# Reordered weight-combination pipeline with partly double-buffered quadrant tiles, and weight quantisation packed into fewer up-projection steps of block 0

A Trainium2 kernel in raw Bass for eight cores, reviewed for correctness before it was run.

## The reference

~~~python
import numpy as np
import jax
import jax.numpy as jnp
def _softmax(x, axis=-1):
    return jax.nn.softmax(x, axis=axis)
def _gelu(x):
    return jax.nn.gelu(x, approximate=True)
def _silu(x):
    return jax.nn.silu(x)
def _sigmoid(x):
    return jax.nn.sigmoid(x)
def _layernorm(x, axis=-1, eps=1e-5):
    m = jnp.mean(x, axis=axis, keepdims=True)
    v = jnp.var(x, axis=axis, keepdims=True)
    return (x - m) / jnp.sqrt(v + eps)
def _scatter_add(tgt, idx, src, axis=0):
    return tgt.at[idx].add(src)
def _segment_sum(src, seg, n):
    return jax.ops.segment_sum(src, seg, n)
kernel_name = 'mk_recurrent_d1_jaxref_2048_cbf732'
def setup_inputs(seed: int = 0):
    np.random.seed(seed)
    _w = jnp.asarray
    def _L0_attn_setup():
        import jax, jax.numpy as jnp
        import numpy as np
        D_MODEL = 2048
        NHEAD = 16
        LN_EPS = 1e-05
        key = jax.random.key(seed)
        ks = jax.random.split(key, 6)
        scale = 1.0 / np.sqrt(D_MODEL)
        return {'x': jax.random.normal(ks[0], (4, 4096, D_MODEL), dtype=jnp.float32), 'Wq': jax.random.normal(ks[1], (D_MODEL, D_MODEL), dtype=jnp.float32) * scale, 'Wv': jax.random.normal(ks[2], (D_MODEL, D_MODEL), dtype=jnp.float32) * scale, 'Wg': jax.random.normal(ks[3], (D_MODEL, D_MODEL), dtype=jnp.float32) * scale, 'Wo': jax.random.normal(ks[4], (D_MODEL, D_MODEL), dtype=jnp.float32) * scale, 'beta': jnp.full((NHEAD,), -0.2, dtype=jnp.float32), 'ln_g': jnp.ones((D_MODEL,), dtype=jnp.float32), 'ln_b': jnp.zeros((D_MODEL,), dtype=jnp.float32)}
    _L0_attn_in = _L0_attn_setup()
    def _L0_ffn_setup():
        import jax, jax.numpy as jnp
        import numpy as np
        DIM = 2048
        INNER = 4 * DIM
        EPS = 1e-05
        def simple_rms_norm(x):
            d = x.shape[-1]
            n = jnp.linalg.norm(x, axis=-1, keepdims=True)
            return x / jnp.maximum(n, 1e-12) * jnp.sqrt(jnp.asarray(d, x.dtype))
        def activation_quant(x):
            scale = 127.0 / jnp.clip(jnp.max(jnp.abs(x), axis=-1, keepdims=True), EPS)
            return jnp.clip(jnp.round(x * scale), -128, 127) / scale
        def weight_quant(w):
            scale = 1.0 / jnp.clip(jnp.mean(jnp.abs(w)), EPS)
            return jnp.clip(jnp.round(w * scale), -1, 1) / scale
        def ste(x, q):
            return x + jax.lax.stop_gradient(q - x)
        def bitlinear158(x, w):
            xn = simple_rms_norm(x)
            xq = ste(xn, activation_quant(xn))
            wq = ste(w, weight_quant(w))
            return jnp.einsum('bsi,oi->bso', xq, wq)
        key = jax.random.key(seed)
        k1, k2, k3 = jax.random.split(key, 3)
        x = jax.random.normal(k1, (4, 2048, DIM), dtype=jnp.float32)
        w1 = jax.random.normal(k2, (INNER, DIM), dtype=jnp.float32) * DIM ** (-0.5)
        w2 = jax.random.normal(k3, (DIM, INNER), dtype=jnp.float32) * INNER ** (-0.5)
        return {'x': x, 'w1': w1, 'w2': w2}
    _L0_ffn_in = _L0_ffn_setup()
    _d = {
        "L0_attn_x": _L0_attn_in["x"],
        "L0_attn_Wq": _L0_attn_in["Wq"],
        "L0_attn_Wv": _L0_attn_in["Wv"],
        "L0_attn_Wg": _L0_attn_in["Wg"],
        "L0_attn_Wo": _L0_attn_in["Wo"],
        "L0_attn_beta": _L0_attn_in["beta"],
        "L0_attn_ln_g": _L0_attn_in["ln_g"],
        "L0_attn_ln_b": _L0_attn_in["ln_b"],
        "L0_ffn_w1": _L0_ffn_in["w1"],
        "L0_ffn_w2": _L0_ffn_in["w2"],
    }
    _x0 = _d["L0_attn_x"]
    _d["L0_attn_x"] = jax.random.normal(jax.random.fold_in(jax.random.key(seed), 1), (2, 16384, 2048), dtype=_x0.dtype)
    del _x0
    return _d
def reference(L0_attn_x, L0_attn_Wq, L0_attn_Wv, L0_attn_Wg, L0_attn_Wo, L0_attn_beta, L0_attn_ln_g, L0_attn_ln_b, L0_ffn_w1, L0_ffn_w2):
    def _L0_attn_ref(x, Wq, Wv, Wg, Wo, beta, ln_g, ln_b):
        import jax, jax.numpy as jnp
        import numpy as np
        D_MODEL = 2048
        NHEAD = 16
        LN_EPS = 1e-05
        B, S, D = x.shape
        H = NHEAD
        Dh = D // H
        q = (x @ Wq).reshape(B, S, H, Dh)
        v = (x @ Wv).reshape(B, S, H, Dh)
        lam = jax.nn.sigmoid(beta)[None, :, None]
        v_t = jnp.moveaxis(v, 1, 0)
        def step(prev, vt):
            new = lam * prev + vt
            return (new, new)
        _, rest = jax.lax.scan(step, v_t[0], v_t[1:])
        states = jnp.concatenate([v_t[:1], rest], axis=0)
        states = jnp.moveaxis(states, 0, 1)
        y = (q * states).reshape(B, S, D)
        mu = jnp.mean(y, axis=-1, keepdims=True)
        var = jnp.var(y, axis=-1, keepdims=True)
        y = (y - mu) * jax.lax.rsqrt(var + LN_EPS) * ln_g + ln_b
        gate = jax.nn.silu(x @ Wg)
        y = y * gate
        return y @ Wo
    def _L0_ffn_ref(x, w1, w2):
        import jax, jax.numpy as jnp
        import numpy as np
        DIM = 2048
        INNER = 4 * DIM
        EPS = 1e-05
        def simple_rms_norm(x):
            d = x.shape[-1]
            n = jnp.linalg.norm(x, axis=-1, keepdims=True)
            return x / jnp.maximum(n, 1e-12) * jnp.sqrt(jnp.asarray(d, x.dtype))
        def activation_quant(x):
            scale = 127.0 / jnp.clip(jnp.max(jnp.abs(x), axis=-1, keepdims=True), EPS)
            return jnp.clip(jnp.round(x * scale), -128, 127) / scale
        def weight_quant(w):
            scale = 1.0 / jnp.clip(jnp.mean(jnp.abs(w)), EPS)
            return jnp.clip(jnp.round(w * scale), -1, 1) / scale
        def ste(x, q):
            return x + jax.lax.stop_gradient(q - x)
        def bitlinear158(x, w):
            xn = simple_rms_norm(x)
            xq = ste(xn, activation_quant(xn))
            wq = ste(w, weight_quant(w))
            return jnp.einsum('bsi,oi->bso', xq, wq)
        h = jax.nn.gelu(bitlinear158(x, w1), approximate=False)
        h = jax.nn.gelu(h, approximate=False)
        return bitlinear158(h, w2)
    x = L0_attn_x
    xn = _layernorm(x, axis=-1)
    s = _L0_attn_ref(xn, L0_attn_Wq, L0_attn_Wv, L0_attn_Wg, L0_attn_Wo, L0_attn_beta, L0_attn_ln_g, L0_attn_ln_b)
    g = _silu(_L0_ffn_ref(xn, L0_ffn_w1, L0_ffn_w2))
    x = x + s * g
    return x
~~~

## The kernel before

This version passed the check below.

Parts that the change does not touch are left out, as marked.

~~~python
import numpy as np
import ml_dtypes
import concourse.bass as bass
import concourse.mybir as mybir
from concourse.bass_utils import run_bass_kernel_spmd
from contextlib import ExitStack
F32 = mybir.dt.float32
BF16 = mybir.dt.bfloat16
FP8 = mybir.dt.float8e4
I32 = mybir.dt.int32
AF = mybir.ActivationFunctionType
ALU = mybir.AluOpType
AX = mybir.AxisListType
D = 2048
INNER = 8192
NCORE = 8
TOK = 4096
PREF = 12288
NPT = PREF // 128
NT = 512
LN_EPS = 1e-5
SQD = 45.254833995939045
SQI = 90.50966799187809
Q, GV, GG, GO = 0, 1, 2, 3
ABS_SHARE = {0: 24, 1: 90, 2: 100, 3: 42}
QUANT_SHARE = {0: 36, 1: 20, 2: 20, 3: 32, 4: 20}
EARLY = 8
NE = EARLY // 2
SPLIT = 5
EARLY_AT = (0, 4, 10)
HR = 64 + EARLY
class Tally:
# ... lines 33 to 41 left out
    def at(self, *name):
        return self.table.get(name, 1)
def share(total, s, steps=64):
    return range(total * s // steps, total * (s + 1) // steps)
ABS_BASE = {0: 0, 1: 24, 2: 114, 3: 214}
QUANT_BASE = {0: 0, 1: 36, 2: 56, 3: 76, 4: 108}
def abs_share(st, s):
    if st == 0:
        return [ABS_BASE[0] + g for g in share(ABS_SHARE[0], s - 48, 16)] if s >= 48 else []
    return [ABS_BASE[st] + g for g in share(ABS_SHARE[st], s)]
PREF_HOME = [0, 1, 2, 3, 0, 1, 2, 3, 0, 1, 2, 4, 0, 1, 2, 4, 0, 1, 4, 0, 1, 4, 0, 1]
def slot_step(k):
# ... lines 54 to 63 left out
def quant_steps(st, s):
    if st == Q:
        return share(QUANT_SHARE[Q], s, 56) if s < 56 else []
    return share(QUANT_SHARE[st], s)
def ring_attn(hf, st, c):
    return 64 * hf + 16 * st + c
# ... lines 70 to 72 left out
    if k >= NE:
        return 192 + 88 * (b - 1) + k
    return 160 + k if b == 1 else 224 + 88 * (b - 2) + k
def ring_down(b, r):
    if b == 0:
        return 160 + NE + r
    return 224 + 88 * (b - 1) + (NE if b < 7 else 0) + r
PASSES = ("M2", "M5", "M4", "M3", "M1", "M6", "M7")
COMBO = {"M2": 0, "M5": 1, "M1": 2, "M6": 3, "M7": 4}
T_PAIR = {2: ((1, 0), (0, 0), -1), 3: ((0, 1), (1, 1), -1), 4: ((0, 0), (1, 1), 1),
          5: ((0, 0), (0, 1), 1), 6: ((1, 0), (1, 1), 1)}
W_PAIR = ((2, 3, 1), (0, 1, 1), (0, 3, 1), (2, 0, -1), (1, 3, -1))
QUADRANT = ((1, 0), (0, 1), (1, 1), (0, 0))
def half_of(n):
    return ((n, 0), (n, 1), (n - 32, 0), (n - 96, 1))[n // 32]
def quad_tile(qd, t):
    a, pz = divmod(qd, 2)
    return 8 * (pz + 2 * (t // 2)) + a + 4 * (t % 2)
QUADS = ((0,), (1, 2), (3, 4), (5,))
def q_row_step(blk):
    return 37 if blk == 1 else 12
def q_step(blk, k):
    return 39 + k * 21 // 15 if blk == 1 else 14 + k * 43 // 15
def combo_at(ic):
    for qd, first in ((6, 8), (7, 24)):
# ... lines 98 to 112 left out
def _program(nc, tables):
    def dt(name, shape, dtyp, kind):
        return nc.dram_tensor(name, shape, dtyp, kind=kind).ap()
# ... lines 116 to 132 left out
    with ExitStack() as ctx:
# ... lines 134 to 137 left out
        OX, OY, ORING, OZ = 0, 65536, 131072, 147456
        OXT, OROW, OMACC, OBG, OQST, OP, OSM = 163840, 172032, 176128, 178176, 194560, 198656, 206848
# ... lines 140 to 154 left out
        xsq = [at(f"xsq{i}", 512, F32, OQST + 2048 * i) for i in range(2)]
        qst = [at(f"qst{i}", 2048, FP8, OQST + 2048 * i) for i in range(2)]
        junk = at("junk", 2048, BF16, OP)
        zb = at("zb", 2048, BF16, OP + 4096)
# ... lines 159 to 162 left out
        sst = [at(f"sst{i}", 2048, BF16, OP + 4096 * i) for i in range(2)]
        wf = [at(f"wf{i}", 4096, FP8, ORING + 4096 * i) for i in range(4)]
        xq = [at(f"xq{i}", 8192, BF16, OX + 16384 * i) for i in range(2)]
        ut = [at(f"ut{i}", 512, F32, OX + 32768 + 2048 * i) for i in range(2)]
# ... lines 167 to 169 left out
        vt = [at(f"vt{i}", 512, F32, OX + 49152 + 2048 * i) for i in range(2)]
        sg = [at(f"sg{i}", 512, F32, OX + 53248 + 2048 * i) for i in range(2)]
        sin = [at(f"sin{i}", 512, BF16, OX + 57344 + 1024 * i) for i in range(4)]
        e1b = [at(f"e1b{i}", 512, F32, OX + 61440 + 2048 * i) for i in range(2)]
        hx = at("hx", 4096, BF16, OBG)
        qh = [at(f"qh{i}", 256, I32, OX + 45056 + 1024 * i) for i in range(4)]
        m2 = [at(f"m2{i}", 2048, F32, OX + 16384 * i) for i in range(2)]
        m5 = [at(f"m5{i}", 2048, F32, OX + 16384 * i + 8192) for i in range(2)]
        c11 = at("c11", 2048, F32, OXT)
        tops = at("tops", 4096, BF16, OBG + 8192)
        sg4 = [at(f"sg4{i}", 512, F32, OX + 53248 + 2048 * i if i < 2 else OQST + 2048 * (i - 2)) for i in range(4)]
        tin = [at(f"tin{i}", 4096, FP8, OX + 4096 * i) for i in range(4)]
        cout = [at(f"cout{i}", 4096, FP8, o) for i, o in enumerate((OBG + 8192, OBG + 12288, OQST, OZ))]
        alb = at("alb", 512, F32, OZ + 4096)
        e2b = at("e2b", 512, F32, OZ + 6144)
        hmax = [at(f"hmax{i}", 512, F32, OZ + 8192 + 2048 * i) for i in range(2)]
        hsum = [at(f"hsum{i}", 512, F32, OZ + 12288 + 2048 * i) for i in range(2)]
        xres = [at(f"xres{i}", 512, F32, OP + 2048 * i) for i in range(4)]
        def small(name, width, dtyp=F32):
            size = {F32: 4, BF16: 2}[dtyp]
            t = at(name, width, dtyp, OSM + spot[0])
            spot[0] += (width * size + 31) // 32 * 32
            return t
        ident = small("identsb", 128)
        ones = small("ones", 128)
# ... lines 195 to 205 left out
        MEAN = small("MEAN", 32)
        VAR = small("VAR", 32)
        RS = small("RS", 32)
        AQ = small("AQ", 32)
# ... lines 210 to 222 left out
        BASE = [small(f"BASE{i}", 64, BF16) for i in range(2)]
# ... lines 224 to 228 left out
        ps = [ctx.enter_context(nc.psum_tensor(f"ps{i}", [128, 512], F32)) for i in range(8)]
        def tally(name):
            return Tally(ctx.enter_context(nc.semaphore(name)), tables.setdefault(name, {}))
        T = tally("t_done")
        V = tally("v_done")
        S = tally("s_done")
        CL = tally("consts_loaded")
        XS = [tally(f"x_loaded{i}") for i in range(4)]
        XT = [tally(f"xt_loaded{i}") for i in range(4)]
        XP = [tally(f"xq_loaded{i}") for i in range(4)]
        P = tally("p_done")
        PF = [[tally(f"pref_loaded{h}{j}") for j in range(4)] for h in range(5)]
        BG = [tally(f"bg_loaded{i}") for i in range(4)]
        RG = [tally(f"ring_loaded{i}") for i in range(4)]
        RF = [tally(f"wq_loaded{i}") for i in range(4)]
        QS = [tally(f"quant_stored{i}") for i in range(2)]
        SS = [tally(f"s_stored{i}") for i in range(2)]
        XR = [tally(f"res_loaded{i}") for i in range(4)]
        SI = [tally(f"s_loaded{i}") for i in range(4)]
        OS = [tally(f"out_stored{i}") for i in range(4)]
        CI = [tally(f"quad_loaded{i}") for i in range(4)]
        CS = [tally(f"combo_stored{i}") for i in range(4)]
        def xn_at(c, n):
            return xn[:, 2048 * c + 512 * n:2048 * c + 512 * n + 512]
        def y_at(c, n):
            return y[:, 2048 * c + 512 * n:2048 * c + 512 * n + 512]
        def tok(t, n):
            return t[:, 512 * n:512 * n + 512]
        def h_at(b, ic):
            i = (64 * b + ic) % HR
            return y[:, 512 * i:512 * i + 512] if i < 64 else hx[:, 512 * (i - 64):512 * (i - 64) + 512]
        def up_bank(blk, ic):
            return ic % 4 if ic >= EARLY and blk < 2 else 4 + ic % 4
        def t_at(t):
            return tops[:, 256 * (t % 16):256 * (t % 16) + 256]
        def unit(dram, blk, u):
            hi, th = QUADRANT[u // 4]
            oc = 8 * hi + 2 * (u % 4)
            return dram[blk, oc:oc + 2, :, 256 * th:256 * th + 256].rearrange("o p t -> p o t")
        def two(ap):
            return ap.rearrange("p (o t) -> p o t", o=2)
        def e2_half(th):
            return e2b[:, 256 * th:256 * th + 256].rearrange("p (o t) -> p o t", o=1).broadcast_to([128, 2, 256])
        def bg_src(g):
            i, hh = g // 2, g % 2
            if i < 64:
                return w1_d[i, :, 1024 * hh:1024 * hh + 1024]
            return w2_d[(i - 64) // 2, :, 2048 * (i % 2) + 1024 * hh:2048 * (i % 2) + 1024 * hh + 1024]
        def quant_dst(j):
            dst = wq1_d if j < 64 else wq2_d
            return dst[(j % 64) // 2, :, 2048 * (j % 2):2048 * (j % 2) + 2048]
        def macc_of(n):
# ... lines 281 to 288 left out
        def sync(b):
            def load_x(n, m):
                i = 4 * n + m
                if n == 4 and m < 2:
                    b.wait_ge(V.sem, V.at("yg", 0, 63))
                elif i >= 4:
                    b.wait_ge(V.sem, V.at("xst", i - 4 if i < 6 else i - 2))
                r = 512 * n + 128 * m
# ... lines 297 to 320 left out
            def store_quant(j):
                b.wait_ge(V.sem, V.at("quant", j))
                b.dma_start(out=quant_dst(j), in_=qst[j % 2][:, :]).then_inc(QS[j % 2].sem, QS[j % 2].up("q", j, k=16))
            def load_pair(j):
                if j >= 2:
                    store_quant(j - 2)
# ... lines 327 to 333 left out
            for n in range(4):
                for c in range(16):
                    load_xt(n, c)
                    if n < 3 and c in (1, 2, 5, 8):
                        load_x(n + 1, (1, 2, 5, 8).index(c))
            for s in range(48, 64):
                for g in abs_share(0, s):
                    load_bg(g, g)
            for st in (GV, GG, GO):
                for s in range(64):
                    for g in abs_share(st, s):
                        load_bg(g, g)
                    if st == GO:
# ... lines 347 to 349 left out
                        for n, c in o0_chunks(s):
                            if (n, c) < (7, 12):
                                load_xt(n + (c + 4) // 16, (c + 4) % 16)
                            if n < 7 and c in (1, 2, 5, 8):
                                load_x(n + 1, (1, 2, 5, 8).index(c))
            for st in range(4):
                for s in range(64):
                    for j in quant_steps(st, s):
                        load_pair(QUANT_BASE[st] + j)
                    if st == GO and s % 2 == 1:
                        load_xq(s // 32, (s // 2) % 16)
            b.wait_ge(QS[0].sem, QS[0].at("q", 62))
            b.wait_ge(QS[1].sem, QS[1].at("q", 63))
            def load_ring(r, src):
                b.wait_ge(T.sem, T.at("blk", r - 4))
                b.dma_start(out=wf[r % 4][:, :], in_=src).then_inc(RF[r % 4].sem, RF[r % 4].up("w", r, k=16))
            for blk in range(8):
                for k in range(0 if blk == 0 else NE, 32):
                    load_ring(ring_up(blk, k), wq1_d[k])
                    if blk == 0 and k >= 3:
                        for j in share(QUANT_SHARE[4], k - 3, 32):
                            load_pair(QUANT_BASE[4] + j)
                if blk == 0:
                    for k in range(29, 32):
                        for j in share(QUANT_SHARE[4], k, 32):
                            load_pair(QUANT_BASE[4] + j)
                    store_quant(126)
                    store_quant(127)
                if blk < 7:
                    for k in range(NE):
                        load_ring(ring_up(blk + 1, k), wq1_d[k])
                if blk == 0:
                    for i in range(2):
                        b.wait_ge(QS[i].sem, QS[i].at("q", 126 + i))
                if blk == 0:
                    for r in range(32):
                        load_ring(ring_down(0, r), wq2_d[r])
                for r in range(56 if blk else 0):
                    m, qd = PASSES[r // 8], r % 8
                    if m in COMBO:
                        if blk == 1:
                            i = (5 * qd + COMBO[m]) % 4
                            b.wait_ge(CS[i].sem, CS[i].at("c", qd, COMBO[m]))
                        load_ring(ring_down(blk, r), wqs_d[COMBO[m], qd])
                    else:
                        load_ring(ring_down(blk, r), wq2_d[quad_tile(qd, 3 if m == "M4" else 0)])
            for i in range(4):
                b.wait_ge(OS[i].sem, OS[i].at("o", 7, 12 + i))
        def pool(b):
            def load_w(hf, st, c):
                r = ring_attn(hf, st, c)
                if r >= 4:
                    b.wait_ge(T.sem, T.at("blk", r - 4))
                b.dma_start(out=wr[r % 4][:, :], in_=W_d[st][c]).then_inc(RG[r % 4].sem, RG[r % 4].up("w", r, k=16))
            def load_pref(g):
                old = home_before(g)
                if old >= 0:
                    b.wait_ge(T.sem, T.at("pz", old))
                elif PREF_HOME[g] == 4:
                    b.wait_ge(V.sem, V.at("xst", 15))
                for i in range(4 * g, 4 * g + 4):
# ... lines 411 to 418 left out
            def add_sum(hf, s):
# ... lines 420 to 423 left out
                else:
                    b.wait_ge(P.sem, P.at("sumy", hf, s - 4))
                    b.tensor_tensor(tok(sumy, n), tok(sumy, n), y_at(c, n), ALU.add).then_inc(P.sem, P.up("sumy", hf, s))
            def add_square(hf, s):
                c, n = divmod(s, 4)
                b.wait_ge(S.sem, S.at("ysq", hf, s))
                if s >= 8:
                    b.wait_ge(P.sem, P.at("sumq", hf, s - 4))
                b.tensor_tensor(tok(sumq, n), tok(sumq, n), sqt[s % 2][:, :], ALU.add).then_inc(P.sem, P.up("sumq", hf, s))
            b.wait_ge(XS[3].sem, XS[3].at("x", 3))
            load_pref(0)
# ... lines 435 to 473 left out
                i = 128 + 16 * blk + c
                b.wait_ge(V.sem, V.at("xqi", i - 4))
                b.wait_ge(S.sem, S.at("xq", i - 4))
                b.dma_start(out=xt[i % 4][:, :], in_=xT_d[blk, c]).then_inc(XP[i % 4].sem, XP[i % 4].up("xt", i, k=16))
            def add_h(ic):
                b.wait_ge(S.sem, S.at("hsq", ic))
                if ic == 0:
                    b.tensor_copy(hsum[0][:, :], hsq[ic % 2][:, :]).then_inc(P.sem, P.up("hsum", ic))
                else:
                    b.wait_ge(P.sem, P.at("hsum", ic - 1))
                    b.tensor_tensor(hsum[0][:, :], hsum[0][:, :], hsq[ic % 2][:, :], ALU.add
                                    ).then_inc(P.sem, P.up("hsum", ic))
            def load_quad(qd):
                for t in range(4):
                    if qd == 0:
                        b.wait_ge(T.sem, T.at("up", 0, 63))
                        for i in range(2):
                            b.wait_ge(QS[i].sem, QS[i].at("q", 126 + i))
                    else:
                        b.wait_ge(V.sem, V.at("combo", qd - 1, 4))
                    b.dma_start(out=tin[t][:, :], in_=wq2_d[quad_tile(qd, t)]).then_inc(CI[t].sem, CI[t].up("t", qd, k=16))
            def store_combo(qd, i):
                k = (5 * qd + i) % 4
                b.wait_ge(V.sem, V.at("combo", qd, i))
                b.dma_start(out=wqs_d[i, qd], in_=cout[k][:, :]).then_inc(CS[k].sem, CS[k].up("c", qd, i, k=16))
            def load_units(blk, x):
                for j in range(4):
                    u = 4 * x + j
                    b.wait_ge(OS[j].sem, OS[j].n)
                    b.dma_start(out=two(xres[j][:, :]), in_=unit(xT_d, blk, u)).then_inc(XR[j].sem, XR[j].up("x", blk, u, k=16))
                    hi, th = QUADRANT[x]
                    oc, t0 = 8 * hi + 2 * j, 512 * (blk % 4) + 256 * th
                    b.dma_start(out=two(sin[j][:, :]), in_=s_d[blk // 4, oc:oc + 2, :, t0:t0 + 256].rearrange("o p t -> p o t")
                                ).then_inc(SI[j].sem, SI[j].up("s", blk, u, k=16))
            def finish(blk, u):
                j = u % 4
                t = sg4[j if blk else j % 2]
# ... lines 511 to 514 left out
                b.wait_ge(P.sem, P.at("gs", blk, u))
                b.tensor_tensor(xres[j][:, :], xres[j][:, :], t[:, :], ALU.add).then_inc(P.sem, P.up("fin", blk, u))
            def store_unit(blk, u):
                j = u % 4
                b.wait_ge(P.sem, P.at("fin", blk, u))
                b.dma_start(out=unit(out_d, blk, u), in_=two(xres[j][:, :])).then_inc(OS[j].sem, OS[j].up("o", blk, u, k=16))
            def load_next(blk, ic):
                if 0 <= ic - q_row_step(blk) + 3 < 4:
                    load_xq(blk + 1, ic - q_row_step(blk) + 3)
                for k in range(12):
                    if q_step(blk, k) + 1 == ic:
                        load_xq(blk + 1, k + 4)
            for ic in range(64):
                add_h(ic)
            load_quad(0)
            for pz in range(4):
                for j in range(4):
                    oc = 4 * pz + j
                    if pz > 0:
                        b.wait_ge(OS[j].sem, OS[j].n)
                    b.dma_start(out=xres[j][:, :], in_=xT_d[0, oc]).then_inc(XR[j].sem, XR[j].up("x", 0, oc, k=16))
                    b.dma_start(out=sin[j][:, :], in_=s_d[0, oc, :, 0:512]).then_inc(SI[j].sem, SI[j].up("s", 0, oc, k=16))
                for qd in QUADS[pz]:
                    for i in range(5):
                        store_combo(qd, i)
                    load_quad(qd + 1)
                for j in range(4):
                    oc = 4 * pz + j
                    finish(0, oc)
                    b.wait_ge(P.sem, P.at("fin", 0, oc))
                    b.dma_start(out=out_d[0, oc], in_=xres[j][:, :]).then_inc(OS[j].sem, OS[j].up("o", 0, oc, k=16))
            for blk in range(1, 8):
                for ic in range(EARLY, 64):
                    if blk == 1:
                        qd, pieces = combo_at(ic)
                        for piece in pieces:
                            if piece % 4 == 3:
                                store_combo(qd, piece // 4)
                            if (qd, piece) == (6, 19):
                                load_quad(7)
                    if blk < 7:
                        load_next(blk, ic)
                for x in range(4):
                    load_units(blk, x)
                    for j in range(4):
                        finish(blk, 4 * x + j)
                        store_unit(blk, 4 * x + j)
        def vector(b):
            def own():
                b.wait_ge(V.sem, V.n)
            b.memset(ones[:, :], 1.0).then_inc(V.sem, V.up())
            b.memset(cons[:, 0:1], LN_EPS).then_inc(V.sem, V.up())
# ... lines 567 to 602 left out
            def x_chunk(n, c):
# ... lines 604 to 606 left out
                own()
                b.tensor_tensor(t[:, :], t[:, :], meanb[:, :], ALU.subtract).then_inc(V.sem, V.up("xc", i))
                if c > 0:
                    x_max(n, c - 1)
                if c == 15:
                    x_max(n, c)
            def refine(f):
# ... lines 614 to 617 left out
                own()
                b.scalar_tensor_tensor(f[:, 8:16], f[:, 8:16], 0.5, f[:, 16:24], ALU.mult, ALU.add).then_inc(V.sem, V.up())
            def x_final(n, bank):
                cc = slice(4 * n, 4 * n + 4)
                b.wait_ge(T.sem, T.at("mtr", n))
                own()
                b.reduce_max(fx[:, 0:4], ps[bank][:, :].rearrange("p (m f) -> p m f", m=4), AX.X
                             ).then_inc(V.sem, V.up("xmx", n))
                b.tensor_tensor(fx[:, 4:8], RS[:, cc], RS[:, cc], ALU.mult).then_inc(V.sem, V.up())
                own()
                b.scalar_tensor_tensor(fx[:, 4:8], VAR[:, cc], float(D), fx[:, 4:8], ALU.mult, ALU.mult
# ... lines 629 to 639 left out
                own()
                b.tensor_tensor(fx[:, 20:24], fx[:, 8:12], RS[:, cc], ALU.mult).then_inc(V.sem, V.up())
                own()
                b.tensor_tensor(fx[:, 20:24], fx[:, 20:24], fx[:, 16:20], ALU.mult).then_inc(V.sem, V.up())
# ... lines 644 to 646 left out
                b.reciprocal(fx[:, 0:4], fx[:, 20:24]).then_inc(V.sem, V.up())
                b.tensor_scalar(E1[:, cc], fx[:, 20:24], 1.0 / 127.0, None, ALU.mult).then_inc(V.sem, V.up())
                own()
                b.scalar_tensor_tensor(fx[:, 0:4], fx[:, 16:20], 127.0, fx[:, 0:4], ALU.mult, ALU.mult
                                       ).then_inc(V.sem, V.up())
                own()
                b.tensor_tensor(AQ[:, cc], fx[:, 0:4], RS[:, cc], ALU.mult).then_inc(V.sem, V.up("xfin", n))
            def pref_expc(g):
                p = g % 2
# ... lines 656 to 673 left out
            def pref_var(g):
# ... lines 675 to 680 left out
                own()
                b.tensor_tensor(pvar[p][:, 2:4], ptm[:, 2:4], ptm[:, 0:2], ALU.subtract).then_inc(V.sem, V.up("pvar", g))
            def pref_bias(g):
                b.wait_ge(S.sem, S.at("pln", g))
# ... lines 685 to 703 left out
            def q_chunk(blk, c):
                i = 128 + 16 * blk + c
                X = XT[i % 4] if blk < 2 else XP[i % 4]
                b.wait_ge(X.sem, X.at("xt", i))
                own()
                b.tensor_tensor(xt[i % 4][:, :], xt[i % 4][:, :], meanb[:, :], ALU.subtract).then_inc(V.sem, V.up())
                own()
                b.tensor_tensor(xti[i % 4][:, :], xt[i % 4][:, :], rsb[:, :], ALU.mult).then_inc(V.sem, V.up("xqi", i))
# ... lines 712 to 749 left out
            def quant_pair(j):
                for hh in range(2):
                    g = 256 + 2 * j + hh
                    b.wait_ge(S.sem, S.at("qs", g))
                    if hh == 0 and j >= 2:
                        b.wait_ge(QS[j % 2].sem, QS[j % 2].at("q", j - 2))
                    b.tensor_scalar(qst[j % 2][:, 1024 * hh:1024 * hh + 1024], bgi[g % 4][:, :], 1.0, -1.0,
                                    ALU.min, ALU.max, saturate=False).then_inc(V.sem, V.up("qf", g))
                V.mark("quant", j)
            def quant_share(st, s, n=64):
                for j in (quant_steps(st, s) if n == 64 else share(QUANT_SHARE[st], s, n)):
                    quant_pair(QUANT_BASE[st] + j)
            for hf in range(2):
# ... lines 763 to 779 left out
                for s, (c, n) in enumerate(steps(hf, GV)):
# ... lines 781 to 789 left out
                    b.tensor_tensor_scan(St[s % 2][:, :], lam[:, c:c + 1].broadcast_to([128, 512]), ps[s % 4][:, :],
                                         carry[:, c:c + 1] if n == 0 else St[(s - 1) % 2][:, 511:512],
                                         ALU.mult, ALU.add).then_inc(V.sem, V.up("scan", hf, s))
                    b.wait_ge(V.sem, V.at("scan", hf, s))
                    b.tensor_tensor(y_at(c, n), St[s % 2][:, :], y_at(c, n), ALU.mult).then_inc(V.sem, V.up("y", hf, s))
# ... lines 795 to 804 left out
                for n in range(4):
# ... lines 806 to 809 left out
                    b.scalar_tensor_tensor(tok(sumq, n), ps[4 + n][:, :], 1.0 / D, nrmt[n % 2][:, :],
                                           ALU.mult, ALU.subtract).then_inc(V.sem, V.up())
                    own()
                    b.tensor_scalar(tok(sumq, n), tok(sumq, n), 0.0, None, ALU.max).then_inc(V.sem, V.up("yvar", hf, n))
                def gated(s):
# ... lines 815 to 817 left out
                    b.scalar_tensor_tensor(y_at(c1, n1), nrmt[s % 2][:, :], lnb[:, c1:c1 + 1], gate[s % 4][:, :],
                                           ALU.add, ALU.mult).then_inc(V.sem, V.up("yg", hf, s))
                for s, (c, n) in enumerate(steps(hf, GG)):
                    own()
# ... lines 822 to 863 left out
            def up_stats(blk, ic):
# ... lines 865 to 873 left out
                if blk > 0 and ic == 0:
                    b.tensor_copy(hsum[p][:, :], hsq[i % 2][:, :]).then_inc(V.sem, V.up("acc", blk, ic))
                elif blk > 0:
                    b.tensor_tensor(hsum[p][:, :], hsum[p][:, :], hsq[i % 2][:, :], ALU.add
                                    ).then_inc(V.sem, V.up("acc", blk, ic))
            def down_evac(blk, pz):
                def scale(j):
                    b.wait_ge(T.sem, T.at("down", blk, pz))
                    if 4 * pz + j >= 2:
                        b.wait_ge(S.sem, S.at("silu", blk, 4 * pz + j - 2))
                    own()
                    b.tensor_tensor(vt[j % 2][:, :], ps[4 * (pz % 2) + j][:, :], e2b[:, :], ALU.mult
                                    ).then_inc(V.sem, V.up("v", blk, 4 * pz + j))
                for j in range(4):
                    scale(j)
            def combo(qd, piece):
                i, q = divmod(piece, 4)
                k = (5 * qd + i) % 4
                ta, tb, sign = W_PAIR[i]
                cc = slice(1024 * q, 1024 * q + 1024)
                if i == 0 and q == 0:
                    for t in range(4):
                        b.wait_ge(CI[t].sem, CI[t].at("t", qd))
                if q == 0:
                    if 5 * qd + i >= 4:
                        b.wait_ge(CS[k].sem, CS[k].at("c", (5 * qd + i - 4) // 5, (5 * qd + i - 4) % 5))
                    elif qd + i == 0:
                        for h in range(2):
                            b.wait_ge(QS[h].sem, QS[h].at("q", 126 + h))
                b.tensor_tensor(cout[k][:, cc], tin[ta][:, cc], tin[tb][:, cc], ALU.add if sign > 0 else ALU.subtract,
                                saturate=False).then_inc(V.sem, V.up("combo", qd, i))
            def q_half(blk, n):
                kc, th = half_of(n)
                if n >= 4:
                    b.wait_ge(S.sem, S.at("hq", blk, n - 4))
                b.tensor_tensor(qh[n % 4][:, :], h_at(blk, kc)[:, 256 * th:256 * th + 256], alb[:, 256 * th:256 * th + 256],
                                ALU.mult).then_inc(V.sem, V.up("qi", blk, n))
            def t_ops(blk, p, k0, k1):
                (ha, ta, sign), (hb, tb) = (T_PAIR[p][0] + (T_PAIR[p][2],)), T_PAIR[p][1]
                for kc in range(k0, k1):
                    t = 32 * (p - 2) + kc
                    b.wait_ge(S.sem, S.at("hq", blk, {2: 64 + kc, 3: 96 + kc}.get(p, 127)))
                    if t >= 16:
                        p0, a0 = 2 + (t - 16) // 32, (t - 16) % 32 // 8
                        b.wait_ge(T.sem, T.at("blk", ring_down(blk, 8 * p0 + 2 * a0 + 1)))
                    b.tensor_tensor(t_at(t), h_at(blk, 32 * ha + kc)[:, 256 * ta:256 * ta + 256],
                                    h_at(blk, 32 * hb + kc)[:, 256 * tb:256 * tb + 256],
                                    ALU.add if sign > 0 else ALU.subtract).then_inc(V.sem, V.up("t", blk, p, kc))
            def part(t, i):
                return t[:, 512 * i:512 * i + 512]
            def out_unit(blk, u, x, y):
                if u >= 2:
                    b.wait_ge(S.sem, S.at("silu", blk, u - 2))
                else:
                    b.wait_ge(S.sem, S.at("silu", blk - 1, 14 + u))
                b.tensor_tensor(vt[u % 2][:, :], x, y, ALU.add).then_inc(V.sem, V.up("sum", blk, u))
                b.wait_ge(V.sem, V.at("sum", blk, u))
                b.tensor_tensor(two(vt[u % 2][:, :]), two(vt[u % 2][:, :]), e2_half(QUADRANT[u // 4][1]), ALU.mult
                                ).then_inc(V.sem, V.up("v", blk, u))
            def down_fast(blk):
                d, e = m2[blk % 2], m5[blk % 2]
                for n in range(96):
                    if blk < 7 and n in EARLY_AT:
                        ic = SPLIT + EARLY_AT.index(n)
                        up_scale(blk + 1, ic)
                        up_stats(blk + 1, ic - 2)
# ... lines 940 to 944 left out
                if blk == 1:
                    for k in range(4):
                        b.wait_ge(CS[k].sem, CS[k].n)
                t_ops(blk, 2, 0, 16)
                for n in range(96, 104):
# ... lines 950 to 959 left out
                for i in range(4):
                    b.tensor_tensor(part(c11, i), ps[i][:, :], part(e, i), ALU.subtract).then_inc(V.sem, V.up())
                    out_unit(blk, i, ps[i][:, :], part(d, i))
                V.mark("c21", blk)
# ... lines 964 to 966 left out
                for i in range(4):
                    b.tensor_tensor(part(d, i), ps[4 + i][:, :], part(d, i), ALU.subtract).then_inc(V.sem, V.up())
                    out_unit(blk, 4 + i, ps[4 + i][:, :], part(e, i))
                V.mark("c12", blk)
# ... lines 971 to 973 left out
                for i in range(4):
                    b.tensor_tensor(part(d, i), part(d, i), ps[i][:, :], ALU.add).then_inc(V.sem, V.up())
                    b.tensor_tensor(part(c11, i), part(c11, i), ps[i][:, :], ALU.add).then_inc(V.sem, V.up("m1", blk))
                t_ops(blk, 5, 16, 32)
                t_ops(blk, 6, 0, 16)
                b.wait_ge(T.sem, T.at("pass", blk, 5))
                for i in range(4):
                    out_unit(blk, 8 + i, ps[4 + i][:, :], part(d, i))
                t_ops(blk, 6, 16, 32)
                b.wait_ge(T.sem, T.at("pass", blk, 6))
                for i in range(4):
                    out_unit(blk, 12 + i, ps[i][:, :], part(c11, i))
                V.mark("c11", blk)
            for blk in range(8):
                for ic in range(EARLY if blk else 0, 64):
                    up_scale(blk, ic)
                    if ic >= (EARLY + 2 if blk else 2):
                        up_stats(blk, ic - 2)
                    if blk == 0 and ic % 2 == 1:
                        quant_share(4, ic // 2, 32)
                    if blk == 1:
                        qd, pieces = combo_at(ic)
                        for piece in pieces:
                            combo(qd, piece)
                    if 1 <= blk < 7:
                        if ic == q_row_step(blk) + 1:
                            q_rows(blk + 1, (4, 5, 6) if blk == 1 else (0, 1, 2))
                        for k in range(16):
                            if q_step(blk, k) == ic:
                                q_chunk(blk + 1, k)
                up_stats(blk, 62)
                up_stats(blk, 63)
# ... lines 1006 to 1060 left out
        def scalar(b):
# ... lines 1062 to 1133 left out
            def absmean(st, s):
                for g in abs_share(st, s):
                    b.wait_ge(BG[g % 4].sem, BG[g % 4].at("bg", g))
                    b.activation(bg[g % 4][:, :], bg[g % 4][:, :], AF.Abs, accum_out=absw[:, g:g + 1]
                                 ).then_inc(S.sem, S.up("abs", g))
            def quant_scale(st, s, n=64):
                for j in (quant_steps(st, s) if n == 64 else share(QUANT_SHARE[st], s, n)):
                    j += QUANT_BASE[st]
# ... lines 1142 to 1191 left out
            for hf in range(2):
# ... lines 1193 to 1225 left out
                for s, (c, n) in enumerate(steps(hf, GO)):
# ... lines 1227 to 1237 left out
                    else:
                        if s % 2 == 1 and s > 3:
                            k = (s - 5) // 2
                            q_conv(k // 16, k % 16)
                        quant_scale(GO, s)
            for k in (30, 31):
                q_conv(1, k % 16)
# ... lines 1245 to 1255 left out
                if i >= 2:
                    b.wait_ge(S.sem, S.at("h", i - 2))
                b.activation(g1[i % 2][:, :], ut[i % 2][:, :], AF.Gelu).then_inc(S.sem, S.up("g1", i))
                if ic > 0 and not (blk and ic == EARLY):
                    square(blk, ic - 1)
                b.wait_ge(S.sem, S.at("g1", i))
                b.activation(h_at(blk, ic), g1[i % 2][:, :], AF.Gelu).then_inc(S.sem, S.up("h", i))
                if ic == 63:
                    square(blk, ic)
            for blk in range(8):
                for ic in range(EARLY if blk else 0, 64):
                    up_act(blk, ic)
                    if blk == 0 and ic % 2 == 1:
                        quant_scale(4, ic // 2, 32)
                    if 1 <= blk < 7:
                        for k in range(16):
                            if q_step(blk, k) == ic:
                                q_conv(blk + 1, k)
                if blk < 7:
                    up_act(blk + 1, 0)
                    up_act(blk + 1, 1)
                b.wait_ge(V.sem, V.at("hn2", blk))
                b.activation(fh[:, 8:16], fh[:, 0:8], AF.Sqrt).then_inc(S.sem, S.up("hnrm", blk))
                if blk < 7:
                    for ic in range(2, SPLIT):
                        up_act(blk + 1, ic)
                for n in range(128 if blk else 64):
                    if blk < 7 and n in EARLY_AT:
                        up_act(blk + 1, SPLIT + EARLY_AT.index(n))
                    for p, at_n, dst in ((0, 90, m2), (1, 122, m5)):
                        if n == at_n:
# ... lines 1287 to 1585 left out
def _blocks(W):
    K, M = W.shape
# ... lines 1588 to 1622 left out
~~~

## The change

The change aims to keep VectorE from waiting on tile loads while it builds the five FP8 weight combinations of each quadrant. `W_ORDER` reorders the combinations so that tiles 1 and 3 are free early and can be reloaded at once. Tiles 0 and 2 alternate between `tin` and a second pair of buffers in the idle `OXT` area, so the next quadrant loads while the current one is combined. The last 20 quantisation pairs are spread over 26 steps instead of 32, so the quantised `w2` is in DRAM before the up projection of block 0 ends.

~~~diff
--- before.py
+++ after.py
@@ -81,8 +81,9 @@
 COMBO = {"M2": 0, "M5": 1, "M1": 2, "M6": 3, "M7": 4}
 T_PAIR = {2: ((1, 0), (0, 0), -1), 3: ((0, 1), (1, 1), -1), 4: ((0, 0), (1, 1), 1),
           5: ((0, 0), (0, 1), 1), 6: ((1, 0), (1, 1), 1)}
 W_PAIR = ((2, 3, 1), (0, 1, 1), (0, 3, 1), (2, 0, -1), (1, 3, -1))
+W_ORDER = (1, 4, 0, 2, 3)
 QUADRANT = ((1, 0), (0, 1), (1, 1), (0, 0))
 def half_of(n):
     return ((n, 0), (n, 1), (n - 32, 0), (n - 96, 1))[n // 32]
 def quad_tile(qd, t):
@@ -178,8 +179,9 @@
         c11 = at("c11", 2048, F32, OXT)
         tops = at("tops", 4096, BF16, OBG + 8192)
         sg4 = [at(f"sg4{i}", 512, F32, OX + 53248 + 2048 * i if i < 2 else OQST + 2048 * (i - 2)) for i in range(4)]
         tin = [at(f"tin{i}", 4096, FP8, OX + 4096 * i) for i in range(4)]
+        tin_b = {0: at("tinb0", 4096, FP8, OXT), 2: at("tinb2", 4096, FP8, OXT + 4096)}
         cout = [at(f"cout{i}", 4096, FP8, o) for i, o in enumerate((OBG + 8192, OBG + 12288, OQST, OZ))]
         alb = at("alb", 512, F32, OZ + 4096)
         e2b = at("e2b", 512, F32, OZ + 6144)
         hmax = [at(f"hmax{i}", 512, F32, OZ + 8192 + 2048 * i) for i in range(2)]
@@ -258,8 +260,10 @@
             i = (64 * b + ic) % HR
             return y[:, 512 * i:512 * i + 512] if i < 64 else hx[:, 512 * (i - 64):512 * (i - 64) + 512]
         def up_bank(blk, ic):
             return ic % 4 if ic >= EARLY and blk < 2 else 4 + ic % 4
+        def tin_of(qd, t):
+            return tin_b[t] if t in (0, 2) and qd in (1, 3, 5) else tin[t]
         def t_at(t):
             return tops[:, 256 * (t % 16):256 * (t % 16) + 256]
         def unit(dram, blk, u):
             hi, th = QUADRANT[u // 4]
@@ -365,15 +369,12 @@
                 b.dma_start(out=wf[r % 4][:, :], in_=src).then_inc(RF[r % 4].sem, RF[r % 4].up("w", r, k=16))
             for blk in range(8):
                 for k in range(0 if blk == 0 else NE, 32):
                     load_ring(ring_up(blk, k), wq1_d[k])
-                    if blk == 0 and k >= 3:
-                        for j in share(QUANT_SHARE[4], k - 3, 32):
+                    if blk == 0 and 3 <= k < 29:
+                        for j in share(QUANT_SHARE[4], k - 3, 26):
                             load_pair(QUANT_BASE[4] + j)
                 if blk == 0:
-                    for k in range(29, 32):
-                        for j in share(QUANT_SHARE[4], k, 32):
-                            load_pair(QUANT_BASE[4] + j)
                     store_quant(126)
                     store_quant(127)
                 if blk < 7:
                     for k in range(NE):
@@ -387,10 +388,11 @@
                 for r in range(56 if blk else 0):
                     m, qd = PASSES[r // 8], r % 8
                     if m in COMBO:
                         if blk == 1:
-                            i = (5 * qd + COMBO[m]) % 4
-                            b.wait_ge(CS[i].sem, CS[i].at("c", qd, COMBO[m]))
+                            i = W_ORDER.index(COMBO[m])
+                            k = (5 * qd + i) % 4
+                            b.wait_ge(CS[k].sem, CS[k].at("c", qd, i))
                         load_ring(ring_down(blk, r), wqs_d[COMBO[m], qd])
                     else:
                         load_ring(ring_down(blk, r), wq2_d[quad_tile(qd, 3 if m == "M4" else 0)])
             for i in range(4):
@@ -482,21 +484,31 @@
                 else:
                     b.wait_ge(P.sem, P.at("hsum", ic - 1))
                     b.tensor_tensor(hsum[0][:, :], hsum[0][:, :], hsq[ic % 2][:, :], ALU.add
                                     ).then_inc(P.sem, P.up("hsum", ic))
-            def load_quad(qd):
-                for t in range(4):
-                    if qd == 0:
-                        b.wait_ge(T.sem, T.at("up", 0, 63))
-                        for i in range(2):
-                            b.wait_ge(QS[i].sem, QS[i].at("q", 126 + i))
-                    else:
-                        b.wait_ge(V.sem, V.at("combo", qd - 1, 4))
-                    b.dma_start(out=tin[t][:, :], in_=wq2_d[quad_tile(qd, t)]).then_inc(CI[t].sem, CI[t].up("t", qd, k=16))
+            def load_tile(qd, t):
+                if qd == 0:
+                    b.wait_ge(T.sem, T.at("up", 0, 63))
+                    for i in range(2):
+                        b.wait_ge(QS[i].sem, QS[i].at("q", 126 + i))
+                elif qd == 7:
+                    b.wait_ge(V.sem, V.at("combo", 6, 4))
+                elif t in (1, 3):
+                    b.wait_ge(V.sem, V.at("combo", qd - 1, t))
+                elif qd > 1:
+                    b.wait_ge(V.sem, V.at("combo", qd - 2, 4))
+                b.dma_start(out=tin_of(qd, t)[:, :], in_=wq2_d[quad_tile(qd, t)]).then_inc(CI[t].sem, CI[t].up("t", qd, k=16))
+            def quad_io(qd):
+                for t in (0, 2):
+                    load_tile(qd + 1, t)
+                for i in range(5):
+                    store_combo(qd, i)
+                    if i in (1, 3):
+                        load_tile(qd + 1, i)
             def store_combo(qd, i):
                 k = (5 * qd + i) % 4
                 b.wait_ge(V.sem, V.at("combo", qd, i))
-                b.dma_start(out=wqs_d[i, qd], in_=cout[k][:, :]).then_inc(CS[k].sem, CS[k].up("c", qd, i, k=16))
+                b.dma_start(out=wqs_d[W_ORDER[i], qd], in_=cout[k][:, :]).then_inc(CS[k].sem, CS[k].up("c", qd, i, k=16))
             def load_units(blk, x):
                 for j in range(4):
                     u = 4 * x + j
                     b.wait_ge(OS[j].sem, OS[j].n)
@@ -525,20 +537,19 @@
                     if q_step(blk, k) + 1 == ic:
                         load_xq(blk + 1, k + 4)
             for ic in range(64):
                 add_h(ic)
-            load_quad(0)
+            for t in (0, 1, 3, 2):
+                load_tile(0, t)
             for pz in range(4):
                 for j in range(4):
                     oc = 4 * pz + j
                     if pz > 0:
                         b.wait_ge(OS[j].sem, OS[j].n)
                     b.dma_start(out=xres[j][:, :], in_=xT_d[0, oc]).then_inc(XR[j].sem, XR[j].up("x", 0, oc, k=16))
                     b.dma_start(out=sin[j][:, :], in_=s_d[0, oc, :, 0:512]).then_inc(SI[j].sem, SI[j].up("s", 0, oc, k=16))
                 for qd in QUADS[pz]:
-                    for i in range(5):
-                        store_combo(qd, i)
-                    load_quad(qd + 1)
+                    quad_io(qd)
                 for j in range(4):
                     oc = 4 * pz + j
                     finish(0, oc)
                     b.wait_ge(P.sem, P.at("fin", 0, oc))
@@ -550,9 +561,10 @@
                         for piece in pieces:
                             if piece % 4 == 3:
                                 store_combo(qd, piece // 4)
                             if (qd, piece) == (6, 19):
-                                load_quad(7)
+                                for t in range(4):
+                                    load_tile(7, t)
                     if blk < 7:
                         load_next(blk, ic)
                 for x in range(4):
                     load_units(blk, x)
@@ -888,20 +900,19 @@
                     scale(j)
             def combo(qd, piece):
                 i, q = divmod(piece, 4)
                 k = (5 * qd + i) % 4
-                ta, tb, sign = W_PAIR[i]
+                ta, tb, sign = W_PAIR[W_ORDER[i]]
                 cc = slice(1024 * q, 1024 * q + 1024)
-                if i == 0 and q == 0:
-                    for t in range(4):
+                if q == 0:
+                    for t in (ta, tb):
                         b.wait_ge(CI[t].sem, CI[t].at("t", qd))
-                if q == 0:
                     if 5 * qd + i >= 4:
                         b.wait_ge(CS[k].sem, CS[k].at("c", (5 * qd + i - 4) // 5, (5 * qd + i - 4) % 5))
                     elif qd + i == 0:
                         for h in range(2):
                             b.wait_ge(QS[h].sem, QS[h].at("q", 126 + h))
-                b.tensor_tensor(cout[k][:, cc], tin[ta][:, cc], tin[tb][:, cc], ALU.add if sign > 0 else ALU.subtract,
+                b.tensor_tensor(cout[k][:, cc], tin_of(qd, ta)[:, cc], tin_of(qd, tb)[:, cc], ALU.add if sign > 0 else ALU.subtract,
                                 saturate=False).then_inc(V.sem, V.up("combo", qd, i))
             def q_half(blk, n):
                 kc, th = half_of(n)
                 if n >= 4:
@@ -988,10 +999,10 @@
                 for ic in range(EARLY if blk else 0, 64):
                     up_scale(blk, ic)
                     if ic >= (EARLY + 2 if blk else 2):
                         up_stats(blk, ic - 2)
-                    if blk == 0 and ic % 2 == 1:
-                        quant_share(4, ic // 2, 32)
+                    if blk == 0 and ic % 2 == 1 and ic < 52:
+                        quant_share(4, ic // 2, 26)
                     if blk == 1:
                         qd, pieces = combo_at(ic)
                         for piece in pieces:
                             combo(qd, piece)
@@ -1264,10 +1275,10 @@
                     square(blk, ic)
             for blk in range(8):
                 for ic in range(EARLY if blk else 0, 64):
                     up_act(blk, ic)
-                    if blk == 0 and ic % 2 == 1:
-                        quant_scale(4, ic // 2, 32)
+                    if blk == 0 and ic % 2 == 1 and ic < 52:
+                        quant_scale(4, ic // 2, 26)
                     if 1 <= blk < 7:
                         for k in range(16):
                             if q_step(blk, k) == ic:
                                 q_conv(blk + 1, k)
~~~

## The check

The check is the build for the chip, then a run in the instruction-level simulator with its race detector on. The run must end, and the outputs must be finite and agree with the reference within bounds. The ways it can end:

A. it passes
B. a data race: two accesses to the same memory (SBUF, PSUM or DRAM) that nothing orders, a PSUM bank conflict among them
C. a semaphore race: a wait that different increments can meet, or an increment or clear that is not ordered with a wait and can change what the wait sees
D. deadlock or hang: instructions wait on each other for ever, whether the build finds the cycle, the simulator stops, or the run times out
E. NaN or inf turns up in an output or on the way
F. wrong values: finite, but they differ from the reference by more than the check allows
G. a read of memory that was never written or still holds another tile's data, or an access out of bounds
H. the build refuses the kernel: no space, an operand or instruction that the hardware rules do not allow, or a check of the builder such as low-precision accumulation
I. the chip stops the program with an error

## The review, before the run

**1. `CI[0]` and `CI[2]`: two loads in flight on one semaphore (least trust).**
- The old `load_quad(qd)` waited for `V.at("combo", qd - 1, 4)`. That combination came after VectorE's waits on every `CI[t]` of quadrant `qd - 1`, so each `CI[t]` had at most one DMA outstanding.
- The new pool order is `for t in (0, 1, 3, 2): load_tile(0, t)`, then eight `xres`/`sin` loads without waits (`pz` is 0), then `quad_io(0)`. That begins with `load_tile(1, 0)` and `load_tile(1, 2)`.
- For `qd == 1` and t in (0, 2) no branch of `load_tile` waits: it is not 0, not 7, not t in (1, 3), and `qd > 1` is false.
- `CI[0]` therefore has the load into `tin[0]` (count to 16) and the load into `tin_b[0]` (count to 32) outstanding together. Nothing waits for the first to land before the second is issued.
- VectorE's `b.wait_ge(CI[t].sem, CI[t].at("t", qd))` asks for 16 at quadrant 0. Increments of either load, or a mix, can reach 16, after which `combo(0, 0)` reads `tin[0]`.
- From `qd = 2` to `qd = 6`, `load_tile(qd, 0)` waits for `combo(qd - 2, 4)`.
- Issue from one Pool queue does not help. The Trainium skill's "DMA: Bandwidth & Descriptors" says DMAs on one queue are not ordered in completion, and asks for one semaphore per in-flight slot.
- The buffers were doubled but `CI` still has four entries. Elsewhere the kernel keeps separate semaphores, such as the twenty `PF` ones, or a wait chain through the consumer, as for `RF`, `QS` and `CS`.

**2. `CI[1]`, `CI[3]`: safe.** `load_tile(qd + 1, 1)` waits for `combo(qd, 1)`, which follows the wait on `CI[1]`. In `W_ORDER` the pairs are (0,1), (1,3), (2,3), (0,3), (2,0), so tile 1 is last read at i = 1 and tile 3 at i = 3. `load_tile(7, t)` waits for `combo(6, 4)`, so it is single as well.

**3. Reuse of the tile bytes: safe.** Quadrants 1, 3 and 5 use `tin_b`; 0, 2, 4, 6 and 7 use `tin`. A reload of tile 0 or 2 waits for `combo(qd - 2, 4)`, the last reader of that buffer. Quadrant 7 waits for quadrant 6.

**4. `OXT` overlay: safe as far as shown.** The two buffers fill 8192 bytes, ending at `OROW`. The last earlier use visible is the quantisation of block 1's chunks in the GO stage. Pool has passed `S.at("hsq", 63)` in `add_h` and `T.at("up", 0, 63)`, both later than those reads. The next `xt` load is at block 1, ic 34, after pool has waited for `combo(5, 4)`. `c11` is first written in `down_fast(1)`.

**5. `cout`, `CS`, `wqs_d`: safe.** VectorE, pool and sync all use the ordinal i for `CS`. The store goes to `wqs_d[W_ORDER[i], qd]`, and sync maps back with `W_ORDER.index(COMBO[m])`. The slot `(5 * qd + i) % 4` and its wait on the store four ordinals back are unchanged. Each `CS[k]` has one store in flight.

**6. Quantisation shares: safe.** Sync uses s = k - 3 for k = 3..28; VectorE and ScalarE use ic // 2 for odd ic < 52. Both give s = 0..25, and `share(20, s, 26)` covers all 20 pairs with at most one per step. The `store_quant(j - 2)` ahead of pair j needs VectorE near ic 2k - 9, whose ring tile is already loaded, so there is no cycle. Pairs 126 and 127 are still stored last.

**7. Deadlock, numerics, build.** Every tile is issued before pool waits on the combinations that need it. Sums of ternary weights do not depend on the order in which combinations are built. Dtypes and shapes are unchanged.

The remaining doubt is whether the detector counts two loads of the same Pool queue as ordered.

A 0.14, B 0.05, C 0.75, D 0.02, E 0.01, F 0.01, G 0.01, H 0.01, I 0.00

Forecast: C.

## The result

The version failed with a semaphore race.

~~~text
SemaphoreRace: DVE (I-12368) waits for semaphore $165 quad_loaded0 >= 16, which can be met by Pool (I-5061) (incremented it to 16) and also by Pool (I-5082) (incremented it to 32): on hardware the wait may pass after either.
~~~

## The repair

A later version passed the same check. Against the failing version:

~~~diff
--- before.py
+++ after.py
@@ -242,33 +242,35 @@
         PF = [[tally(f"pref_loaded{h}{j}") for j in range(4)] for h in range(5)]
         BG = [tally(f"bg_loaded{i}") for i in range(4)]
         RG = [tally(f"ring_loaded{i}") for i in range(4)]
         RF = [tally(f"wq_loaded{i}") for i in range(4)]
         QS = [tally(f"quant_stored{i}") for i in range(2)]
         SS = [tally(f"s_stored{i}") for i in range(2)]
         XR = [tally(f"res_loaded{i}") for i in range(4)]
         SI = [tally(f"s_loaded{i}") for i in range(4)]
         OS = [tally(f"out_stored{i}") for i in range(4)]
-        CI = [tally(f"quad_loaded{i}") for i in range(4)]
+        CI = [tally(f"quad_loaded{i}") for i in range(6)]
         CS = [tally(f"combo_stored{i}") for i in range(4)]
         def xn_at(c, n):
             return xn[:, 2048 * c + 512 * n:2048 * c + 512 * n + 512]
         def y_at(c, n):
             return y[:, 2048 * c + 512 * n:2048 * c + 512 * n + 512]
         def tok(t, n):
             return t[:, 512 * n:512 * n + 512]
         def h_at(b, ic):
             i = (64 * b + ic) % HR
             return y[:, 512 * i:512 * i + 512] if i < 64 else hx[:, 512 * (i - 64):512 * (i - 64) + 512]
         def up_bank(blk, ic):
             return ic % 4 if ic >= EARLY and blk < 2 else 4 + ic % 4
         def tin_of(qd, t):
             return tin_b[t] if t in (0, 2) and qd in (1, 3, 5) else tin[t]
+        def quad_sem(qd, t):
+            return CI[4 + t // 2] if t in (0, 2) and qd in (1, 3, 5) else CI[t]
         def t_at(t):
             return tops[:, 256 * (t % 16):256 * (t % 16) + 256]
         def unit(dram, blk, u):
             hi, th = QUADRANT[u // 4]
             oc = 8 * hi + 2 * (u % 4)
             return dram[blk, oc:oc + 2, :, 256 * th:256 * th + 256].rearrange("o p t -> p o t")
         def two(ap):
             return ap.rearrange("p (o t) -> p o t", o=2)
         def e2_half(th):
@@ -490,19 +492,19 @@
                     b.wait_ge(T.sem, T.at("up", 0, 63))
                     for i in range(2):
                         b.wait_ge(QS[i].sem, QS[i].at("q", 126 + i))
                 elif qd == 7:
                     b.wait_ge(V.sem, V.at("combo", 6, 4))
                 elif t in (1, 3):
                     b.wait_ge(V.sem, V.at("combo", qd - 1, t))
                 elif qd > 1:
                     b.wait_ge(V.sem, V.at("combo", qd - 2, 4))
-                b.dma_start(out=tin_of(qd, t)[:, :], in_=wq2_d[quad_tile(qd, t)]).then_inc(CI[t].sem, CI[t].up("t", qd, k=16))
+                b.dma_start(out=tin_of(qd, t)[:, :], in_=wq2_d[quad_tile(qd, t)]).then_inc(quad_sem(qd, t).sem, quad_sem(qd, t).up("t", qd, k=16))
             def quad_io(qd):
                 for t in (0, 2):
                     load_tile(qd + 1, t)
                 for i in range(5):
                     store_combo(qd, i)
                     if i in (1, 3):
                         load_tile(qd + 1, i)
             def store_combo(qd, i):
                 k = (5 * qd + i) % 4
~~~

## Which parts matter

Each of these was run through the same check:

- only the part of the repair at lines 251 to 251 (from `CI = [tally(f"quad_loaded{i}") for i in range(4)]`) of the failing version: failed with a semaphore race, as before
- only the part of the repair at lines 266 to 266 (from `def t_at(t):`) of the failing version: failed with a semaphore race, as before
- the repair without its part at lines 251 to 251 (from `CI = [tally(f"quad_loaded{i}") for i in range(4)]`) of the failing version: was refused by the build ("IndexError: list index out of range /   line 553, in pool: quad_io(qd) /   line 504, in quad_io: load_tile(qd + 1, t)")
- the repair without its part at lines 499 to 499 (from `b.dma_start(out=tin_of(qd, t)[:, :], in_=wq2_d[quad_tile(qd, t)]).then`) of the failing version: failed with a semaphore race, as before

## Why

**The fault.** Quadrant 1's loads of tiles 0 and 2 are issued without waiting for quadrant 0's loads of the same tiles. Both quadrants count on the same semaphore.

The lines are in `load_tile`:

- `elif qd > 1:` is the last condition. For `qd == 1` and t in (0, 2) no branch waits.
- The DMA ends in `.then_inc(CI[t].sem, CI[t].up("t", qd, k=16))`, whichever of `tin` and `tin_b` it fills.

**Order of events on Pool.**

1. `for t in (0, 1, 3, 2): load_tile(0, t)` issues the first load on `CI[0]`, which brings it to 16.
2. With `pz` 0 the `xres` and `sin` loads follow without waits.
3. `quad_io(0)` begins with `load_tile(1, 0)`. That is the second load on `CI[0]`, which brings it to 32.

VectorE waits in `combo` with `b.wait_ge(CI[t].sem, CI[t].at("t", qd))`. For quadrant 0 and tile 0 the value is 16. It appears at i = 0, 3 and 4, and the message does not say which of these is I-12368.

Nothing makes step 3 wait until 16 has been seen, so increments of both loads can meet the wait. That is the message: `quad_loaded0 >= 16`, met by the increment to 16 and by the one to 32. `CI[2]` has the same fault by the same lines; the tool names only the first.

From `qd = 2` to `qd = 6` the load for `qd` waits for `combo(qd - 2, 4)`, which comes after VectorE's wait on the store of `(qd - 2, 0)`, issued after the load for `qd - 1` on the same queue.

**What the repair does.** `CI` grows to six, and `quad_sem` sends the `tin_b` loads of quadrants 1, 3 and 5 to `CI[4]` and `CI[5]`. `CI[0]` and `CI[2]` then count quadrants 0, 2, 4, 6 and 7 as 16, 32, 48, 64 and 80.

Each next load on them waits for a last combination that comes after VectorE's wait on the previous value. One load at a time is in flight on each of these two, so the reported race is removed, not hidden.

**Which parts count.** Two more semaphores alone fail as before, and so does the definition of `quad_sem` alone. Without the change to the `dma_start` line the race stays. Without the larger `CI` the build stops with an `IndexError`. So the changed increment cures the race, and the other two parts are what it needs. The repair without `quad_sem`, and the increment alone, are not shown as run.

**What is not settled.** The printed repair has no hunk in `combo`. Its wait still reads `CI[t].sem, CI[t].at("t", qd)`.

For quadrants 1, 3 and 5 and tiles 0 and 2, `CI[0]` and `CI[2]` no longer record that name. `at` is `self.table.get(name, 1)`, so if only `up` records these names, the wait asks for 1. That has long been met. No printed line waits on `CI[4]` or `CI[5]`.

The run passed all the same. A likely reason is that i = 0 uses tiles 0 and 1, so each of quadrants 1, 3 and 5 first waits for its `CI[1]` value, and `quad_io` issues that load after both `tin_b` loads on the same queue. No run shows that the detector relies on this.

Giving `combo` the wait `quad_sem(qd, t).sem, quad_sem(qd, t).at("t", qd)` would make the order explicit (not run).

## On a chip

It can do harm: the Trainium skill's "DMA: Bandwidth & Descriptors" reports stale data on trn2 when two DMAs in flight share a semaphore, because early completions of the later one fill the count. By that page's strongly ordered increments, quadrant 0's tile 0 is also covered by the wait on `CI[1]`, whose load is issued later, so tile 2, issued last and counted on the shared `CI[2]`, looks the more exposed. No chip run is shown.

## The review in hindsight

The review was right, and it named the semaphore, the two loads and the wait value that the tool reported. The deciding step was evaluating `load_tile` for `qd == 1` and t in (0, 2): "no branch of `load_tile` waits". It then asked whether VectorE's 16 could be reached with the second load outstanding. Comparing with the old wait on `combo(qd - 1, 4)` showed which guarantee had been lost.

There is one gap, about harm on a chip and not about the reported race. It gave `combo(0, 0)` reading `tin[0]` as the place of harm and did not weigh that this combination also waits for `CI[1]`, which has a single load in flight, issued after tile 0's. Tile 2 of quadrant 0, issued last by `for t in (0, 1, 3, 2)`, has no such second cover before `combo(0, 2)`.

The doubt it left, whether the detector takes two loads of one Pool queue as ordered, is answered for semaphore counts: it does not.

## What to carry to other kernels

When a buffer is doubled so that its next load can start early, count the DMAs that can be outstanding on each semaphore. The old wait on the consumer may have been all that kept that number at one. Where a wait has to tell one load from the other, give each in-flight buffer its own semaphore or keep a wait chain through the consumer, since issue from one queue does not make the counts of two loads distinguishable. When a load moves to another semaphore, follow the consumer's wait as well: here a passing run left that wait on the old one.
